# A change to a kernel

A Trainium2 kernel in Tile. Each change is traced through the code before it is run; then its result is given, and at the end why.

## The inputs

From the reference program:

~~~python
kernel_name = 'mk_adj_preln_d4_adj_128_7f21da'
~~~

The reference program's inputs, by name, type and shape:

~~~text
x: float32 [2708, 128]
adj: float32 [2708, 2708]
L0_gnn_weight: float32 [128, 128]
L0_gnn_att_src: float32 [1, 128]
L0_gnn_att_dst: float32 [1, 128]
L1_gnn_weight: float32 [128, 128]
L2_gnn_W_n: float32 [128, 128]
L2_gnn_b_n: float32 [128]
L2_gnn_W_c: float32 [128, 128]
L2_gnn_b_c: float32 [128]
L2_gnn_gamma: float32 [128]
L2_gnn_beta: float32 [128]
L3_gnn_W: float32 [128, 128]
L3_gnn_a: float32 [1, 256]
~~~

## The kernel

This version passes the check below. Parts that the changes do not touch are left out, as marked.

~~~python
from contextlib import ExitStack
import concourse.bass as bass
import concourse.tile as tile
from concourse import mybir
from concourse.masks import make_identity
from concourse._compat import with_exitstack
F32 = mybir.dt.float32
BF16 = mybir.dt.bfloat16
I32 = mybir.dt.int32
F32R = mybir.dt.float32r
AF = mybir.ActivationFunctionType
ALU = mybir.AluOpType
AX = mybir.AxisListType
@with_exitstack
def kernel_body(
    ctx: ExitStack,
    tc: tile.TileContext,
    x: bass.AP,
    adj: bass.AP,
    adj_t: bass.AP,
    w0: bass.AP,
    att_src: bass.AP,
# ... lines 23 to 33 left out
):
    nc = tc.nc
    P = 128
    N, D = x.shape
    assert D == P
    T = -(-N // P)
    TF = N // P
    NPAD = T * P
    TAIL = N - TF * P
    HALF = N // 2
    BW = 452
    CUTS = [0, BW, 2 * BW, HALF, HALF + BW, HALF + 2 * BW, N]
    BLK = list(zip(CUTS[:-1], CUTS[1:]))
    NB = len(BLK)
    NSTREAM, NKEEP = 4, 3
    E0 = [(c, min(c + 512, N)) for c in range(0, N, 512)]
    TILES = [range(c // P, min(c // P + 4, T)) for c, _ in E0]
    CUT = 3 * 512
    NLAST = 4
    def rows(t):
        return min(P, N - t * P)
    def fill(a, src, t):
        if rows(t) < P:
            nc.gpsimd.memset(a, 0.0)
        nc.sync.dma_start(a[: rows(t), :], src[t * P : t * P + rows(t), :])
        return a
    def cols(t):
        return slice(t * P, (t + 1) * P)
    def vcols(t):
        return slice(t * P, t * P + rows(t))
    dram = ctx.enter_context(tc.tile_pool(name="dram", bufs=1, space=bass.MemoryType.DRAM))
    const = ctx.enter_context(tc.tile_pool(name="const", bufs=1))
    big = ctx.enter_context(tc.tile_pool(name="big", bufs=1))
    small = ctx.enter_context(tc.tile_pool(name="small", bufs=2))
    stage = ctx.enter_context(tc.tile_pool(name="stage", bufs=4))
    ps_acc = ctx.enter_context(tc.tile_pool(name="ps_acc", bufs=1, space=bass.MemoryType.PSUM))
    ps = ctx.enter_context(tc.tile_pool(name="ps", bufs=2, space=bass.MemoryType.PSUM))
    def bank():
        return ps.tile([P, 512], F32, tag="bank", name="bank")
    def acc_bank(b):
        return ps_acc.tile([P, 512], F32, tag=f"acc{b}", name=f"acc{b}")
    xs = big.tile([P, T, D], F32, name="xs")
# ... lines 76 to 82 left out
    ident = const.tile([P, P], F32, name="ident")
    make_identity(nc, ident)
    ones = const.tile([P, P], F32, name="ones")
    nc.gpsimd.memset(ones, 1.0)
    neg_half = const.tile([P, T], F32, name="neg_half")
    nc.gpsimd.memset(neg_half, -0.5)
    def load(name, shape, src, queue):
        t = const.tile(shape, F32, name=name)
        queue.dma_start(t, src)
        return t
    def vectors(name, vs, queue):
        row = const.tile([len(vs), P], F32, name=name + "_r")
        for i, v in enumerate(vs):
            queue.dma_start(row[i : i + 1, :], v.rearrange("(o p) -> o p", o=1))
        p = bank()
        nc.tensor.transpose(p[:, : len(vs)], row, ident[: len(vs), : len(vs)])
        t = const.tile([P, len(vs)], F32, name=name)
        nc.vector.tensor_copy(t, p[:, : len(vs)])
        return t
    w0_sb = load("w0_sb", [P, P], w0, nc.scalar)
    att = vectors("att", (att_src[0], att_dst[0]), nc.scalar)
    def transposed(name, w):
        p = bank()
        nc.tensor.transpose(p[:, :P], w, ident)
        t = const.tile([P, P], F32, name=name)
        nc.vector.tensor_copy(t, p[:, :P])
        return t
    def with_scores(name, w_rhs, w_lhs, pair):
        e = const.tile([P, P + 2], F32, name=name)
        nc.vector.tensor_copy(e[:, :P], w_rhs)
        p = bank()
        nc.tensor.matmul(p[:, :2], w_lhs, pair, start=True, stop=True)
        nc.vector.tensor_copy(e[:, P:], p[:, :2])
        spread = const.tile([P, 2, P], F32, name=name + "_s")
        for i in range(2):
            nc.vector.tensor_copy(spread[:, i, :], e[:, P + i : P + i + 1].to_broadcast([P, P]))
        return e, spread
    w0_ext, w0_spread = with_scores("w0_ext", transposed("w0_t", w0_sb), w0_sb, att)
    hn = big.tile([P, T, D], F32, name="hn")
    hT = big.tile([P, NPAD], F32, name="hT")
    hs = big.tile([P, T, P + 2], F32, name="hs")
    yT = big.tile([P, NPAD], F32, name="yT")
    row_a = big.tile([P, NPAD], F32, name="row_a")
    row_b = big.tile([P, NPAD], F32, name="row_b")
    nc.gpsimd.memset(yT[:, N:], 0.0)
    def inv_sqrt(dst, src, add):
        n = src.shape[-1]
        s = small.tile([P, T], F32, tag="isq", name="isq")
        nc.vector.tensor_scalar_add(s[:, :n], src, add)
        nc.gpsimd.tensor_tensor(dst, s[:, :n], neg_half[:, :n], ALU.pow)
    st = big.tile([P, T, 6], F32, name="st")
    mv = big.tile([P, T, 2], F32, name="mv")
    rstd = big.tile([P, T], F32, name="rstd")
    shift = big.tile([P, T], F32, name="shift")
    def layernorm(b, dst, factor=None):
        ts = slice(TILES[b][0], TILES[b][-1] + 1)
# ... lines 139 to 145 left out
        for t in TILES[b]:
            nc.scalar.activation(
                dst[:, t, :], xs[:, t, :], AF.Relu, bias=shift[:, t : t + 1], scale=rstd[:, t : t + 1]
            )
    def turned(p, src, tiles, flat=None):
        for q, t in enumerate(tiles):
            nc.tensor.transpose(p[:, cols(q)], src[:, cols(t)] if flat else src[:, t, :], ident)
    def spans(b):
        lo = E0[b][0]
        return slice(lo, lo + len(TILES[b]) * P)
    def project(ext, t0, p):
        w = P + 2
        n = min(3, T - t0)
        for t in range(t0, t0 + n):
            nc.tensor.matmul(p[:, (t - t0) * w : (t - t0 + 1) * w], hT[:, cols(t)], ext, start=True, stop=True)
        nc.vector.tensor_copy(hs[:, t0 : t0 + n, :].rearrange("p t w -> p (t w)"), p[:, : n * w])
    def evacuate(b, dst, acc):
        lo, hi = E0[b]
        if b % 2:
            nc.vector.tensor_copy(dst[:, lo:hi], acc[:, : hi - lo])
        else:
            nc.scalar.copy(dst[:, lo:hi], acc[:, : hi - lo])
    def aggregate(stationary, moving, accs, start, stop, blocks=range(NB)):
        parts = stationary if isinstance(stationary, list) else [stationary]
        for b in blocks:
            lo, hi = E0[b]
            for i, w in enumerate(parts):
                nc.tensor.matmul(
                    accs[b][:, : hi - lo],
                    w,
                    moving[:, lo:hi],
                    start=start and i == 0,
                    stop=stop and i == len(parts) - 1,
                )
    def product(order, stationary, load, blocks, finish):
        accs = [acc_bank(b) for b in range(NB)]
        for i, t in enumerate(order[:-NLAST]):
            a = load(t)
            aggregate(stationary(t), a, accs, i == 0, False)
        last = [(t, load(t)) for t in order[-NLAST:]]
        for b in blocks:
            for t, a in last:
                aggregate(stationary(t), a, accs, False, t == order[-1], [b])
            finish(b, accs[b])
    with ExitStack() as stack:
        keep = stack.enter_context(tc.tile_pool(name="keep", bufs=1))
        stream = stack.enter_context(tc.tile_pool(name="stream", bufs=NSTREAM))
        ctx2 = stack.enter_context(ExitStack())
        kept = {}
        pools = [stream]
        edge_pool = tc.tile_pool(name="edge", bufs=3)
        edge = edge_pool.__enter__()
        def load_rows(src, t):
            if src is adj and t >= T - NKEEP:
                a = kept[t] = keep.tile([P, N], F32, tag=f"keep{t}", name=f"keep{t}")
            else:
                pool = pools[0]
                pools.append(pools.pop(0))
                a = pool.tile([P, N], F32, tag="a", name="a")
            return fill(a, src, t)
# ... lines 206 to 218 left out
        e_hi = const.tile([P, T], F32, name="e_hi")
        e_lo = const.tile([P, T], F32, name="e_lo")
        e_neg = const.tile([P, T], F32, name="e_neg")
# ... lines 222 to 224 left out
        pick = const.tile([P, len(E0), len(E0)], F32, name="pick")
# ... lines 226 to 228 left out
        deg = const.tile([P, T], F32, name="deg")
        nc.gpsimd.memset(deg, 0.0)
        accs = [acc_bank(b) for b in range(NB)]
        den = bank()
        ndone, held, waiting = 0, {}, []
        def degrees(t, a):
            row_sum = nc.scalar.activation(hT[:, :N], a, AF.Identity, accum_out=deg[:, t : t + 1])
            if t < 3:
                tc.keep_in_program_order(row_sum)
        for t in range(T):
# ... lines 239 to 241 left out
            for h, (h0, h1) in enumerate(((0, CUT), (CUT, N))):
                w = h1 - h0
                tau = edge.tile([P, w], F32, tag=f"tau{h}", name=f"tau{h}", bufs=3)
# ... lines 245 to 257 left out
                if t % 3 or t == TF:
                    for b in range(3 * h, 3 * h + 3):
# ... lines 260 to 267 left out
                        ndone += 1
            waiting.append((t, a))
            if t >= 3:
                degrees(*waiting.pop(0))
            if t == 6:
                w1_sb = load("w1_sb", [P, P], w1, nc.sync)
# ... lines 274 to 285 left out
        deg1 = const.tile([P, T], F32, name="deg1")
        nc.vector.tensor_scalar_add(deg1, deg, 1.0)
        dis = const.tile([P, T], F32, name="dis")
        inv_sqrt(dis, deg1, 1e-8)
        den_sb = small.tile([8, 512], F32, tag="den_sb", name="den_sb", bufs=1)
# ... lines 291 to 294 left out
        rden = small.tile([P, 4, 8], F32, tag="rden", name="rden", bufs=1)
# ... lines 296 to 309 left out
        more = ctx2.enter_context(tc.tile_pool(name="more", bufs=3))
        pools = [stream] * NSTREAM + [more] * 3
        rdeg = const.tile([P, T], F32, name="rdeg")
        nc.vector.scalar_tensor_tensor(rdeg, deg, 0.0, deg, ALU.is_equal, ALU.add)
        nc.vector.reciprocal(rdeg, rdeg)
        rdeg_d = dram.tile([NPAD], F32, name="rdeg_d")
        nc.scalar.dma_start(rdeg_d.rearrange("(t p) -> p t", p=P), rdeg)
        nc.scalar.dma_start(row_a[:, :N], rdeg_d[:N].partition_broadcast(P))
        def load_plus_one(t):
            a = load_rows(adj_t, t)
            r = rows(t)
            nc.vector.tensor_add(a[:r, vcols(t)], a[:r, vcols(t)], ident[:r, :r])
            return a
        h2 = hs[:, :, :P]
        def finish1(b, acc):
            evacuate(b, yT, acc)
            n = len(TILES[b])
            p = bank()
            o = stage.tile([P, 4, P], F32, tag="o", name="o", bufs=2)
            for q, t in enumerate(TILES[b]):
                nc.tensor.matmul(p[:, cols(q)], yT[:, cols(t)], w1_sb, start=True, stop=True)
            for q, t in enumerate(TILES[b]):
                nc.scalar.activation(o[:, q, :], p[:, cols(q)], AF.Relu, scale=dis[:, t : t + 1])
            ts = slice(TILES[b][0], TILES[b][-1] + 1)
            nc.vector.tensor_add(xs[:, ts, :], xs[:, ts, :], o[:, :n, :])
            layernorm(b, h2)
        product(list(range(T)), lambda t: hn[:, t, :], load_plus_one, [4, 5, 0, 1, 2, 3], finish1)
        bias = small.tile([P, 1], F32, tag="bias", name="bias")
        nc.vector.tensor_add(bias, vecs[:, 0:1], vecs[:, 1:2])
        st2 = small.tile([P, NB, 6], F32, tag="st2", name="st2", bufs=1)
        tot = small.tile([P, 8], F32, tag="tot", name="tot", bufs=1)
        turns = list(range(NB))
        low = const.tile([P, T], F32, name="low")
        nc.gpsimd.memset(low, 0.0)
        unchecked = []
        def low_bits(t, a):
            junk = (yT, row_b)[t % 2][:, :N]
            bits = junk.bitcast(I32)
            m = nc.vector.tensor_scalar(bits, a.bitcast(I32), 0xFFF, None, ALU.bitwise_and)
            n = nc.scalar.activation(junk, bits, AF.Identity, accum_out=low[:, t : t + 1])
            if len(unchecked) > 1:
                tc.keep_in_program_order(m)
                tc.keep_in_program_order(n)
        def load_with_turn(t):
            a = kept[t] if t in kept else load_rows(adj, t)
            unchecked.append((t, a))
            if 3 <= t < TF - 2 or t == TF:
                for _ in range(min(2, len(unchecked))):
                    low_bits(*unchecked.pop(0))
            if t not in kept and turns:
                b = turns.pop(0)
                p = bank()
                turned(p, h2, TILES[b])
                nc.vector.tensor_copy(hT[:, spans(b)], p[:, : len(TILES[b]) * P])
            return a
        def finish2(b, acc):
            lo, hi = E0[b]
            nc.vector.tensor_mul(yT[:, lo:hi], acc[:, : hi - lo], row_a[:, lo:hi])
            p = bank()
            nc.tensor.matmul(p[:, : hi - lo], wc_t, hT[:, lo:hi], start=True, stop=False)
            nc.tensor.matmul(p[:, : hi - lo], wn_t, yT[:, lo:hi], start=False, stop=True)
            nc.scalar.activation(row_b[:, lo:hi], p[:, : hi - lo], AF.Identity, bias=bias)
            nc.vector.bn_stats(st2[:, b, :], row_b[:, lo:hi])
        order2 = [TF - 2, TF - 1] + list(range(TF - 2)) + [TF]
        product(order2, lambda t: h2[:, t, :], load_with_turn, range(NB), finish2)
        assert not unchecked
        nc.vector.bn_aggr(tot[:, 0:2], st2)
        inv_sqrt(tot[:, 4:5], tot[:, 1:2], 1e-5)
        nc.vector.tensor_mul(tot[:, 5:6], vecs[:, 2:3], tot[:, 4:5])
        nc.vector.scalar_tensor_tensor(tot[:, 2:3], tot[:, 0:1], -1.0, tot[:, 5:6], ALU.mult, ALU.mult)
        nc.vector.tensor_add(tot[:, 6:7], tot[:, 2:3], vecs[:, 3:4])
    CH = P - 4
    NC = T
    NE = T
    NS = 2 * NE
    c_col, r_col = hs[:, :, P], hs[:, :, P + 1]
    xw_d = dram.tile([NPAD, D], F32, name="xw_d")
    pre_d = dram.tile([4 * NC, N], F32, name="pre_d")
    keepers = ctx.enter_context(tc.tile_pool(name="keepers", bufs=1))
    steps = ctx.enter_context(tc.tile_pool(name="steps", bufs=4))
    pools = [steps]
    def stream_rows(src, t):
        pool = pools[0]
        pools.append(pools.pop(0))
        return fill(pool.tile([P, N], F32, tag="rows", name="rows"), src, t)
    dflat = keepers.tile([P, max(2 * N, NS * P)], F32, name="dflat")
    dmat = dflat[:, : NS * P].rearrange("p (s q) -> p s q", q=P)
    xw_s = [keepers.tile([P, P], F32, name=f"xw{i}") for i in range(4)]
    xw_i = keepers.tile([P, NE], I32, name="xw_i")
    row_i = keepers.tile([P, NS], I32, name="row_i")
    pre_i = keepers.tile([P, NS], I32, name="pre_i")
    EVEN = CH // 16 * 16
    row_j = keepers.tile([16, NS], I32, name="row_j")
    c_rel = keepers.tile([P, NE], F32, name="c_rel")
    c_exp = keepers.tile([P, NE], F32, name="c_exp")
    r_exp = keepers.tile([P, T], F32, name="r_exp")
    flag = keepers.tile([1, 1], I32, name="flag")
    def gather(out, src, idx):
        return nc.gpsimd.indirect_dma_start(
            out=out,
            out_offset=None,
            in_=src,
            in_offset=bass.IndirectOffsetOnAxis(ap=idx, axis=0),
        )
    gathered_rows = [b[:, :N] for b in (hT, row_b, hs.rearrange("p t w -> p (t w)"), yT)]
    def high_bits(dst, src):
        nc.vector.tensor_scalar(dst.bitcast(I32), src.bitcast(I32), -4096, None, ALU.bitwise_and)
    def gather_rows(a, s):
        gather(a[:EVEN, :], adj_t[:, :], row_i[:EVEN, s : s + 1])
        return gather(a[EVEN:CH, :], adj_t[:, :], row_j[: CH - EVEN, s : s + 1])
    def fetch_xw(s):
        gather(xw_s[s % 4], xw_d[:, :], xw_i[:, s : s + 1])
    with tc.tile_pool(name="tab", bufs=1) as tab, tc.tile_pool(name="tabs", bufs=2) as tabs:
        def tt(name, shape, a, b, op, dtype=F32, tag=None):
            o = tab.tile(shape, dtype, tag=tag or name, name=name)
            nc.vector.tensor_tensor(o, a, b, op)
            return o
        def iota(name, shape, pattern, mult, base=0):
            o = const.tile(shape, F32, name=name)
            nc.gpsimd.iota(o, pattern, base=base, channel_multiplier=mult, allow_small_or_imprecise_dtypes=True)
            return o
        node = iota("node", [P, T], [[P, T]], 1)
        by_ch = iota("by_ch", [P, NC + 1], [[CH, NC + 1]], 0)
        by_p = iota("by_p", [P, NE + 1], [[P, NE + 1]], 0)
        lane = iota("lane", [P, P], [[1, P]], 0)
        part = iota("part", [P, 1], [[0, 1]], 1)
        tile_base = iota("tile_base", [P, T], [[P, T]], 0)
        valid = const.tile([P, T], F32, name="valid")
        nc.vector.tensor_scalar(valid, node, float(N), None, ALU.is_lt)
        far = const.tile([P, T], F32, name="far")
        nc.vector.tensor_scalar(far, valid, -1.0, 3.0e4, ALU.add, ALU.mult)
        ones_b = const.tile([P, P], BF16, name="ones_b")
        nc.vector.memset(ones_b, 1.0)
        before = const.tile([P, P], BF16, name="before")
        nc.vector.tensor_scalar(before, lane, part, None, ALU.is_gt)
        first = const.tile([P, P], F32, name="first")
        nc.vector.memset(first, 0.0)
        nc.vector.memset(first[0:1, :], 1.0)
        is_lo = const.tile([P, 1], F32, name="is_lo")
        is_hi = const.tile([P, 1], F32, name="is_hi")
        for o, m in ((0, is_lo), (1, is_hi)):
            nc.vector.tensor_scalar(m, part, float(CH + o), None, ALU.is_equal)
            two = const.tile([P, 1], F32, name=f"two{o}")
            nc.vector.tensor_scalar(two, part, float(CH + 2 + o), None, ALU.is_equal)
            nc.vector.tensor_add(m, m, two)
        slope_hi = const.tile([P, 1], F32, name="slope_hi")
        nc.vector.tensor_scalar(slope_hi, is_lo, -0.99, 1.0, ALU.mult, ALU.add)
        slope_lo = const.tile([P, 1], F32, name="slope_lo")
        nc.vector.tensor_scalar(slope_lo, is_hi, 0.99, 0.01, ALU.mult, ALU.add)
        tiny = const.tile([P, 1], F32, name="tiny")
        nc.vector.memset(tiny, 1e-18)
        r_of = tab.tile([P, T], F32, name="r_of")
        rowsum = tab.tile([P, T], F32, name="rowsum")
        nc.vector.memset(rowsum, 0.0)
        pick_b = const.tile([P, NB, NB], BF16, name="pick_b")
        nc.vector.tensor_copy(pick_b, pick)
        none_b = const.tile([P, NB], BF16, name="none_b")
# ... lines 467 to 472 left out
        for b in range(NB):
# ... lines 474 to 498 left out
            for c in range(new.start, new.stop, 3):
                m = min(3, new.stop - c)
                diag = tabs.tile([P, 4, P], F32, tag="diag", name="diag")
# ... lines 502 to 513 left out
        for c in range(0, T, 3):
            m = min(3, T - c)
            own = tabs.tile([P, 3, P], BF16, tag="own", name="own", bufs=1)
            tie = tabs.tile([P, 3, P], BF16, tag="tie", name="tie", bufs=1)
# ... lines 518 to 523 left out
            for q in range(m):
                t = c + q
                r = rows(t)
                if t:
                    bits = tabs.tile([P, N], BF16, tag="bits", name="bits")
# ... lines 529 to 541 left out
                nc.tensor.matmul(
                    rk[:NB, o : o + r], pick_b[:r, t // 4, :], own[:r, q, :r], start=False, stop=(t == T - 1)
                )
        rk_sb = tab.tile([8, 512], F32, name="rk_sb")
        nc.vector.tensor_copy(rk_sb[:NB], rk[:NB])
        p = bank()
        for q in range(4):
            nc.tensor.transpose(p[:, q * 8 : q * 8 + NB], rk_sb[:NB, cols(q)], ident[:NB, :NB])
        below = tab.tile([P, T], F32, name="below")
        nc.vector.tensor_sub(below, tile_base, rowsum)
        rank = tab.tile([P, T], F32, name="rank")
# ... lines 553 to 560 left out
        nc.vector.tensor_add(rank[:TAIL, TF:], below[:TAIL, TF:], counted[:TAIL, 5, TF - 20 : T - 20])
        negc = tt("negc", [P, T], far, c_col, ALU.subtract)
        nc.scalar.activation(r_exp, r_of, AF.Exp)
        r_low = tab.tile([P, T], F32, name="r_low")
        nc.scalar.activation(r_low, r_of, AF.Exp, scale=0.01)
        nc.vector.tensor_scalar_mul(row_a[:, :N], row_b[:, :N], -0.99)
        def over(x, n):
            return x[:, :, None].to_broadcast([P, T, n])
        def along(x, n):
            return x[:, None, :].to_broadcast([P, T, n])
        ge = tt("ge", [P, T, NC + 1], over(rank, NC + 1), along(by_ch, NC + 1), ALU.is_ge)
        wts = tab.tile([P, T, 2 * NC], F32, name="wts")
        lt = tt("lt", [P, T, NC], over(rank, NC), along(by_ch[:, :NC], NC), ALU.is_lt, tag="w3")
        nc.vector.tensor_mul(wts[:, :, :NC], lt, over(r_low, NC))
        nc.vector.tensor_mul(wts[:, :, NC:], ge[:, :, 1:], over(r_exp, NC))
        accs = [acc_bank(b) for b in range(3)]
        def sums(t):
            if t < NEARLY:
                a = early_rows[t]
                nc.sync.dma_start(a, adj_t[cols(t), :])
            else:
                a = stream_rows(adj_t, t)
            for b in range(3):
                for h in range(2):
                    lo, hi = BLK[b + 3 * h]
                    nc.tensor.matmul(
                        accs[b][64 * h : 64 * h + 2 * NC, : hi - lo],
                        wts[:, t, :],
                        a[:, lo:hi],
                        start=(t == 0),
                        stop=(t == T - 1),
                    )
        early_rows = [dflat[:, :N], dflat[:, N : 2 * N], hn.rearrange("p t d -> p (t d)")[:, :N], yT[:, :N]]
        NEARLY = len(early_rows)
        for t in range(NEARLY):
            sums(t)
        ohc = tt("ohc", [P, T, NC], ge[:, :, :NC], ge[:, :, 1:], ALU.subtract)
        nth = tab.tile([P, T], F32, name="nth")
        nc.vector.tensor_reduce(nth, ge[:, :, 1:NC], AX.X, ALU.add)
        slot = tab.tile([P, T], F32, name="slot")
        nc.vector.scalar_tensor_tensor(slot, nth, float(-CH), rank, ALU.mult, ALU.add)
        def pieces(name, x, n):
            out = []
            for i in range(n):
                h = tab.tile([P, T], BF16, name=f"{name}{i}")
                nc.vector.tensor_copy(h, x)
                out.append(h)
                if i < n - 1:
                    rest = tab.tile([P, T], F32, name=f"{name}r{i}")
                    nc.vector.tensor_sub(rest, x, h)
                    x = rest
            return out
        def placed(name, onehot, lanes, groups, p):
            w = len(sum(groups, [])) * NC
            hs_ = lanes[:, : T * P].rearrange("p (t q) -> p t q", q=P)
            nc.vector.tensor_tensor(hs_, along(lane, P), over(slot, P), ALU.is_equal)
            lo = 0 if name == "k" else 5 * NC * T
            rhs = row_b.bitcast(BF16)[:, lo : lo + T * w].rearrange("p (t s) -> p t s", s=w)
            for i, v in enumerate(sum(groups, [])):
                nc.vector.tensor_mul(rhs[:, :, i * NC : (i + 1) * NC], onehot, over(v, NC))
            for t in range(T):
                nc.tensor.matmul(p[:, :w], hs_[:, t, :], rhs[:, t, :], start=(t == 0), stop=(t == T - 1))
        def joined(dst, p, at, n):
            if n == 1:
                nc.vector.tensor_copy(dst, p[:, at * NC : (at + 1) * NC])
            else:
                nc.vector.tensor_reduce(
                    dst, p[:, at * NC : (at + n) * NC].rearrange("p (i b) -> p b i", b=NC), AX.X, ALU.add
                )
        node_v = tt("node_v", [P, T], node, valid, ALU.mult)
        node_p = pieces("node_p", node_v, 2)
        r_p = pieces("r_p", r_of, 3)
# ... lines 633 to 635 left out
        ktab = tab.tile([P, 2 * NC], F32, name="ktab")
# ... lines 637 to 640 left out
        edges = tab.tile([P, NC], F32, name="edges")
        nc.vector.tensor_copy(edges, p[:, :NC])
        gej = tab.tile([P, T, NC + 1], F32, name="gej")
# ... lines 644 to 650 left out
        many = tab.tile([P, NC], F32, name="many")
# ... lines 652 to 662 left out
        def row(name, n=NC):
            return tab.tile([P, n], F32, name=name)
        def square(x):
            return x[:, :, None].to_broadcast([P, NC, NC])
        def square_t(x):
            return x[:, None, :].to_broadcast([P, NC, NC])
        def gathered(name, m, x):
            v = tt("sq_v", [P, NC, NC], m, square_t(x), ALU.mult, tag="w3")
            o = row(name)
            nc.vector.tensor_reduce(o, v, AX.X, ALU.add)
            return o
        def sums_before(name, x):
            o = row(name)
            nc.vector.tensor_tensor_scan(o, ones[:, :NC], x, 0.0, ALU.mult, ALU.add)
            nc.vector.tensor_sub(o, o, x)
            return o
# ... lines 679 to 714 left out
        ahead = tt("ahead", [P, NC, NC], square(key), square_t(key), ALU.is_gt, tag="ohc")
# ... lines 716 to 738 left out
        at = row("at", T)
# ... lines 740 to 770 left out
        sel = yT[:, : NS * NC].rearrange("p (e h b) -> p e h b", h=2, b=NC)
        sel_v = yT[:, NS * NC : 2 * NS * NC].rearrange("p (e h b) -> p e h b", h=2, b=NC)
        nc.vector.tensor_tensor(sel[:, :, 1, :], square(lane[:, 1 : NE + 1]), square_t(order), ALU.is_equal)
        early = tt("early", [P, NE, NC], square(lane[:, :NE]), square_t(order), ALU.is_ge, tag="w3")
        nc.vector.tensor_mul(early, early, square_t(n_own))
        at_e = row("at_e")
        nc.vector.tensor_reduce(at_e, early, AX.X, ALU.add)
        nc.vector.scalar_tensor_tensor(at_e, lane[:, :NE], float(P), at_e, ALU.mult, ALU.subtract)
        row_end = row("row_end")
        nc.vector.tensor_scalar(t_key, inrow, -1.0, -far_down, ALU.add, ALU.mult)
        nc.vector.tensor_add(row_beg, row_beg, t_key)
        nc.vector.tensor_add(row_end, row_beg, many)
# ... lines 783 to 785 left out
        def pick(name, x):
            nc.vector.tensor_mul(sel_v, sel, x[:, None, None, :].to_broadcast([P, NE, 2, NC]))
            o = tab.tile([P, NE, 2], F32, name=name)
            nc.vector.tensor_reduce(o, sel_v, AX.X, ALU.add)
            return o
        nc.vector.tensor_copy(row_i, pick("row_f", ktab[:, NC:]).rearrange("p e h -> p (e h)"))
        nc.scalar.dma_start(row_j[: CH - EVEN, :], row_i[EVEN:CH, :])
        chunk = pick("chunk", lane[:, :NC])
        up = tab.tile([P, 1], F32, name="up")
# ... lines 795 to 797 left out
        second = tab.tile([P, NE], F32, name="second")
# ... lines 799 to 801 left out
        c_two = tab.tile([P, NE, 2], F32, name="c_two")
        gone = row("gone")
        nc.vector.tensor_mul(gone, c_tab, second)
        nc.vector.tensor_sub(c_two[:, :, 0], c_tab, gone)
        nc.vector.scalar_tensor_tensor(c_two[:, :, 0], second, -3.0e4, c_two[:, :, 0], ALU.mult, ALU.add)
        nc.vector.tensor_scalar(second, second, -1.0, 3.0e4, ALU.add, ALU.mult)
        nc.vector.tensor_add(c_two[:, :, 1], gone, second)
        c_two = c_two.rearrange("p e h -> p (e h)")
        for h in range(2):
            gather_rows(gathered_rows[h], h)
        r_hi = row("r_hi", NS)
        nc.vector.tensor_scalar(r_hi, r_step, slope_hi, None, ALU.mult)
        r_lo = row("r_lo", NS)
        nc.vector.tensor_scalar(r_lo, r_step, slope_lo, None, ALU.mult)
        FIRST = 28
        def densities(s0):
            n = min(4, NS - s0)
            diag = tabs.tile([P, 4, P], F32, tag="diag", name="diag")
            z = dmat[:, s0 : s0 + n, :]
            lower = tabs.tile([P, 4, P], F32, tag="lower", name="lower", bufs=1)
            nc.vector.tensor_tensor(
                diag[:, :n],
                ident[:, None, :].to_broadcast([P, n, P]),
                c_two[:, s0 : s0 + n, None].to_broadcast([P, n, P]),
                ALU.mult,
            )
            p = bank()
            nc.tensor.matmul(
                p[:, : n * P], ones, diag[:, :n].rearrange("p s q -> p (s q)"), start=True, stop=True
            )
            for q in range(n):
                s = s0 + q
                nc.scalar.activation(z[:, q, :], p[:, cols(q)], AF.Exp, bias=r_hi[:, s : s + 1], scale=slope_hi)
                nc.scalar.activation(lower[:, q, :], p[:, cols(q)], AF.Exp, bias=r_lo[:, s : s + 1], scale=slope_lo)
            nc.vector.tensor_max(z, z, lower[:, :n])
        for s0 in range(0, FIRST, 4):
            densities(s0)
        low_all = tab.tile([P, 1], F32, name="low_all")
        nc.vector.tensor_reduce(low_all, low, AX.X, ALU.add)
        p = acc_bank(4)
        nc.tensor.matmul(p[:1, :1], low_all, ones[:, 0:1], start=True, stop=True)
        flag_f = tab.tile([1, 1], F32, name="flag_f")
        nc.vector.tensor_scalar(flag_f, p[:1, :1], 0.0, None, ALU.is_gt)
        nc.vector.tensor_copy(flag, flag_f)
        for t in range(NEARLY, T):
            sums(t)
        for s0 in range(FIRST, NS, 4):
            densities(s0)
        flat = hn.rearrange("p t d -> p (t d)")
        pre_hi = yT[:, :HALF]
        pre_lo = yT[:, HALF : 2 * HALF]
        with tc.high_priority():
            for b in range(3):
                lo, hi = BLK[b]
                nc.scalar.copy(flat[: 2 * NC, lo:hi], accs[b][: 2 * NC, : hi - lo])
                nc.vector.tensor_copy(flat[64 : 64 + 2 * NC, lo:hi], accs[b][64 : 64 + 2 * NC, : hi - lo])
                w = 64 + 2 * NC
                high_bits(pre_hi[:w, lo:hi], flat[:w, lo:hi])
                nc.vector.tensor_sub(pre_lo[:w, lo:hi], flat[:w, lo:hi], pre_hi[:w, lo:hi])
            for o, part_sb in ((0, pre_hi), (2 * NC, pre_lo)):
                for h, queue in enumerate((nc.sync, nc.scalar)):
                    queue.dma_start(
                        pre_d[o : o + 2 * NC, h * HALF : (h + 1) * HALF], part_sb[64 * h : 64 * h + 2 * NC, :HALF]
                    )
    def fetch(s, a=None):
        a = gathered_rows[s % 4] if a is None else a
        if s >= 2:
            one = gather_rows(a, s)
            if s < 4:
                tc.keep_in_program_order(one)
        gather(a[CH:, :], pre_d[:, :], pre_i[: P - CH, s : s + 1])
        return a
    ahead = {s: fetch(s) for s in range(4)}
    def rest(exact, stack3):
        rows_of = dict(ahead)
        accs = [acc_bank(b) for b in range(NB)]
        done = {}
        def spread_values(s):
            xw, e = done.pop(s)
            for b, (lo, hi) in enumerate(E0):
                m = nc.tensor.matmul(accs[b][:, : hi - lo], xw, e[:, lo:hi], start=(s == 0), stop=(s == NE - 1))
                tc.keep_in_program_order(m)
        def halved(a):
            r = steps.tile([P, N], F32R, tag="rows", name="rows")
            tc.keep_in_program_order(nc.vector.tensor_copy(r, a))
            return r
        with tc.tile_pool(name="att", bufs=2) as attp:
            terms = {}
            def prepare(s, h):
                if s >= NE:
                    return
                q = 2 * s + h
                if not exact:
                    a = rows_of.pop(q) if q in rows_of else fetch(q)
                    terms.setdefault(s, []).append((dmat[:, q, :], a))
                    return
                if q in rows_of:
                    r = halved(rows_of.pop(q))
                else:
                    r = fetch(q, steps.tile([P, N], F32R, tag="rows", name="rows"))
                d_hi = attp.tile([P, P], F32R, tag=f"d_hi{h}", name="d_hi")
                d_lo = attp.tile([P, P], F32R, tag=f"d_lo{h}", name="d_lo")
                tc.keep_in_program_order(nc.vector.tensor_copy(d_hi, dmat[:, q, :]))
                tc.keep_in_program_order(nc.vector.tensor_sub(d_lo, dmat[:, q, :], d_hi))
                terms.setdefault(s, []).extend([(d_hi, r), (d_lo, r)])
            for h in range(2):
                prepare(0, h)
            for s in range(NE):
                if s >= 3:
                    fetch_xw(s)
                xw = xw_s[s % 4]
                tc.keep_in_program_order(nc.vector.tensor_scalar_mul(xw, xw, c_exp[:, s : s + 1]))
                e = attp.tile([P, N], F32, tag="e", name="e")
                ln = attp.tile([P, N], F32, tag="ln", name="ln", bufs=1)
                tc.keep_in_program_order(
                    nc.vector.tensor_scalar(e, row_a[:, :N], c_rel[:, s : s + 1], 0.0, ALU.add, ALU.max)
                )
                prepare(s + 1, 0)
                products = terms.pop(s)
                beg = 0
                for b, (lo, hi) in enumerate(E0):
                    num = bank()
                    for i, (d, a) in enumerate(products):
                        m = nc.tensor.matmul(
                            num[:, : hi - lo], d, a[:, lo:hi], start=(i == 0), stop=(i == len(products) - 1)
                        )
                        tc.keep_in_program_order(m)
                    nc.scalar.activation(ln[:, lo:hi], num[:, : hi - lo], AF.Ln, bias=tiny)
                    if b in (2, 4, 5):
                        tc.keep_in_program_order(nc.vector.tensor_sub(e[:, beg:hi], e[:, beg:hi], ln[:, beg:hi]))
                        beg = hi
                prepare(s + 1, 1)
                nc.scalar.activation(e, e, AF.Exp)
                again = attp.tile([P, 1], F32, tag="again", name="again")
                tc.keep_in_program_order(nc.scalar.activation(again, tiny, AF.Ln))
                done[s] = (xw, e)
                if s:
                    spread_values(s - 1)
            spread_values(NE - 1)
        scale = small.tile([P, T], F32, tag="scale", name="scale")
        nc.vector.scalar_tensor_tensor(scale, deg, 0.0, r_exp, ALU.not_equal, ALU.mult)
        if exact:
            split = stack3.enter_context(tc.tile_pool(name="split", bufs=1))
            y_hi = split.tile([P, T, D], F32R, name="y_hi")
            y_lo = split.tile([P, T, D], F32R, name="y_lo")
        for b in range(NB):
            evacuate(b, yT, accs[b])
            p = bank()
            turned(p, yT, TILES[b], True)
            for q, t in enumerate(TILES[b]):
                nc.vector.tensor_scalar_mul(hn[:, t, :], p[:, cols(q)], scale[:, t : t + 1])
            if exact:
                ts = slice(TILES[b][0], TILES[b][-1] + 1)
                nc.vector.tensor_copy(y_hi[:, ts, :], hn[:, ts, :])
                nc.vector.tensor_sub(y_lo[:, ts, :], hn[:, ts, :], y_hi[:, ts, :])
        def finish3(b, acc):
            evacuate(b, yT, acc)
            p = bank()
            turned(p, yT, TILES[b], True)
            t0 = TILES[b][0]
            f = len([t for t in TILES[b] if t < TF])
            nc.vector.tensor_add(
                xs[:, t0 : t0 + f, :].rearrange("p t d -> p (t d)"),
                xs[:, t0 : t0 + f, :].rearrange("p t d -> p (t d)"),
                p[:, : f * P],
            )
            nc.sync.dma_start(
                out[t0 * P : (t0 + f) * P, :].rearrange("(t p) d -> p t d", p=P), xs[:, t0 : t0 + f, :]
            )
            if f < len(TILES[b]):
                nc.vector.tensor_add(xs[:TAIL, TF, :], xs[:TAIL, TF, :], p[:TAIL, cols(f)])
                nc.sync.dma_start(out[TF * P :, :], xs[:TAIL, TF, :])
        def y_of(t):
            return [y_hi[:, t, :], y_lo[:, t, :]] if exact else [hn[:, t, :]]
        with tc.tile_pool(name="late", bufs=1 if exact else 3) as late:
            pools[:] = [steps] * 4 + [late] * 3
            spare = gathered_rows[:3]
            def load_halved(t):
                a = spare[t % 4] if t % 4 < 3 else late.tile([P, N], F32, tag="rows", name="rows")
                return halved(fill(a, adj_t, t))
            product(
                list(range(T)),
                y_of,
                load_halved if exact else lambda t: stream_rows(adj_t, t),
                range(NB),
                finish3,
            )
    some_low = nc.values_load(flag[0:1, 0:1], min_val=0, max_val=1, skip_runtime_bounds_check_because="0 or 1")
    with tc.If(some_low > 0) as general:
        with ExitStack() as s3:
            rest(False, s3)
    with general.Else():
        with ExitStack() as s3:
            rest(True, s3)
_INS = [
    "x", "adj", "adj_t", "L0_gnn_weight", "L0_gnn_att_src", "L0_gnn_att_dst", "L1_gnn_weight", "L2_gnn_W_n",
    "L2_gnn_b_n", "L2_gnn_W_c", "L2_gnn_b_c", "L2_gnn_gamma", "L2_gnn_beta", "L3_gnn_W", "L3_gnn_a",
]
_OUTS = [((2708, 128), "float32")]
def kernel(**inputs):
    import numpy as _np
    import concourse.bacc as _bacc
    import concourse.tile as _tile
    from concourse import mybir as _mybir
    from concourse.bass_utils import run_bass_kernel_spmd as _run
    nc = _bacc.Bacc("TRN2", target_bir_lowering=False, num_devices=1)
    inputs = dict(inputs, adj_t=_np.asarray(inputs["adj"]).T)
    arrays, args = {}, []
    for name in _INS:
        a = _np.ascontiguousarray(inputs[name])
        arrays[f"in_{name}_dram"] = a
        args.append(nc.dram_tensor(f"in_{name}_dram", a.shape, _mybir.dt.from_np(a.dtype), kind="ExternalInput").ap())
    for i, (shape, dtype) in enumerate(_OUTS):
        dt = _mybir.dt.from_np(_np.dtype(dtype))
        args.append(nc.dram_tensor(f"out_{i}_dram", shape, dt, kind="ExternalOutput").ap())
    with _tile.TileContext(nc) as tc:
        kernel_body(tc, *args)
    r = _run(nc, [arrays], core_ids=[0])
    got = tuple(r.results[0][f"out_{i}_dram"] for i in range(len(_OUTS)))
    return got[0]
~~~

## The check

Each version is built for the chip and then run in the instruction-level simulator with its race detector on. The run must end, and the outputs must be finite and agree with the reference within bounds. A version can fail by a data race, a semaphore race, a deadlock, NaN or inf, wrong values, a read of memory that it has not written, or a refusal by the build. The simulator fills memory that was never written with NaN and refuses most reads of bytes that still belong to an earlier tile. Tile gives a tile its slot at its first write; tiles of one tag take their slots in the order in which the code first writes them, while other ready work may be reordered; a deadlock over slots is found when the kernel is built.

## Change 1, to the kernel above

~~~diff
--- before.py
+++ after.py
@@ -387,11 +387,6 @@
     pre_d = dram.tile([4 * NC, N], F32, name="pre_d")
     keepers = ctx.enter_context(tc.tile_pool(name="keepers", bufs=1))
     steps = ctx.enter_context(tc.tile_pool(name="steps", bufs=4))
-    pools = [steps]
-    def stream_rows(src, t):
-        pool = pools[0]
-        pools.append(pools.pop(0))
-        return fill(pool.tile([P, N], F32, tag="rows", name="rows"), src, t)
     dflat = keepers.tile([P, max(2 * N, NS * P)], F32, name="dflat")
     dmat = dflat[:, : NS * P].rearrange("p (s q) -> p s q", q=P)
     xw_s = [keepers.tile([P, P], F32, name=f"xw{i}") for i in range(4)]
@@ -411,12 +406,14 @@
             in_=src,
             in_offset=bass.IndirectOffsetOnAxis(ap=idx, axis=0),
         )
-    gathered_rows = [b[:, :N] for b in (hT, row_b, hs.rearrange("p t w -> p (t w)"), yT)]
+    def regained(name, dtype):
+        return big.tile([P, N], dtype, tag=name, name=name)
     def high_bits(dst, src):
         nc.vector.tensor_scalar(dst.bitcast(I32), src.bitcast(I32), -4096, None, ALU.bitwise_and)
     def gather_rows(a, s):
         gather(a[:EVEN, :], adj_t[:, :], row_i[:EVEN, s : s + 1])
-        return gather(a[EVEN:CH, :], adj_t[:, :], row_j[: CH - EVEN, s : s + 1])
+        gather(a[EVEN:CH, :], adj_t[:, :], row_j[: CH - EVEN, s : s + 1])
+        return a
     def fetch_xw(s):
         gather(xw_s[s % 4], xw_d[:, :], xw_i[:, s : s + 1])
     with tc.tile_pool(name="tab", bufs=1) as tab, tc.tile_pool(name="tabs", bufs=2) as tabs:
@@ -575,23 +572,27 @@
         nc.vector.tensor_mul(wts[:, :, NC:], ge[:, :, 1:], over(r_exp, NC))
         accs = [acc_bank(b) for b in range(3)]
         def sums(t):
+            r = rows(t)
             if t < NEARLY:
                 a = early_rows[t]
-                nc.sync.dma_start(a, adj_t[cols(t), :])
+            elif t in LATER:
+                a = regained(LATER[t], F32)
             else:
-                a = stream_rows(adj_t, t)
+                a = steps.tile([P, N], F32, tag="rows", name="rows")
+            nc.sync.dma_start(a[:r, :], adj_t[t * P : t * P + r, :])
             for b in range(3):
                 for h in range(2):
                     lo, hi = BLK[b + 3 * h]
                     nc.tensor.matmul(
                         accs[b][64 * h : 64 * h + 2 * NC, : hi - lo],
-                        wts[:, t, :],
-                        a[:, lo:hi],
+                        wts[:r, t, :],
+                        a[:r, lo:hi],
                         start=(t == 0),
                         stop=(t == T - 1),
                     )
         early_rows = [dflat[:, :N], dflat[:, N : 2 * N], hn.rearrange("p t d -> p (t d)")[:, :N], yT[:, :N]]
         NEARLY = len(early_rows)
+        LATER = {NEARLY + 4: "hs", T - 3: "hT", T - 2: "row_b"}
         for t in range(NEARLY):
             sums(t)
         ohc = tt("ohc", [P, T, NC], ge[:, :, :NC], ge[:, :, 1:], ALU.subtract)
@@ -807,8 +808,6 @@
         nc.vector.tensor_scalar(second, second, -1.0, 3.0e4, ALU.add, ALU.mult)
         nc.vector.tensor_add(c_two[:, :, 1], gone, second)
         c_two = c_two.rearrange("p e h -> p (e h)")
-        for h in range(2):
-            gather_rows(gathered_rows[h], h)
         r_hi = row("r_hi", NS)
         nc.vector.tensor_scalar(r_hi, r_step, slope_hi, None, ALU.mult)
         r_lo = row("r_lo", NS)
@@ -845,6 +844,7 @@
         nc.vector.tensor_copy(flag, flag_f)
         for t in range(NEARLY, T):
             sums(t)
+        fetched = {s: gather_rows(steps.tile([P, N], F32, tag="rows", name="rows"), s) for s in range(4)}
         for s0 in range(FIRST, NS, 4):
             densities(s0)
         flat = hn.rearrange("p t d -> p (t d)")
@@ -863,17 +863,14 @@
                     queue.dma_start(
                         pre_d[o : o + 2 * NC, h * HALF : (h + 1) * HALF], part_sb[64 * h : 64 * h + 2 * NC, :HALF]
                     )
-    def fetch(s, a=None):
-        a = gathered_rows[s % 4] if a is None else a
-        if s >= 2:
-            one = gather_rows(a, s)
-            if s < 4:
-                tc.keep_in_program_order(one)
+    def carry(s, a):
         gather(a[CH:, :], pre_d[:, :], pre_i[: P - CH, s : s + 1])
         return a
-    ahead = {s: fetch(s) for s in range(4)}
+    def fetch(s):
+        return carry(s, gather_rows(steps.tile([P, N], F32, tag="rows", name="rows"), s))
+    fetched = {s: carry(s, a) for s, a in fetched.items()}
     def rest(exact, stack3):
-        rows_of = dict(ahead)
+        rows_of = dict(fetched)
         accs = [acc_bank(b) for b in range(NB)]
         done = {}
         def spread_values(s):
@@ -881,34 +878,33 @@
             for b, (lo, hi) in enumerate(E0):
                 m = nc.tensor.matmul(accs[b][:, : hi - lo], xw, e[:, lo:hi], start=(s == 0), stop=(s == NE - 1))
                 tc.keep_in_program_order(m)
-        def halved(a):
-            r = steps.tile([P, N], F32R, tag="rows", name="rows")
-            tc.keep_in_program_order(nc.vector.tensor_copy(r, a))
-            return r
         with tc.tile_pool(name="att", bufs=2) as attp:
             terms = {}
-            def prepare(s, h):
-                if s >= NE:
-                    return
-                q = 2 * s + h
-                if not exact:
-                    a = rows_of.pop(q) if q in rows_of else fetch(q)
-                    terms.setdefault(s, []).append((dmat[:, q, :], a))
-                    return
-                if q in rows_of:
-                    r = halved(rows_of.pop(q))
-                else:
-                    r = fetch(q, steps.tile([P, N], F32R, tag="rows", name="rows"))
-                d_hi = attp.tile([P, P], F32R, tag=f"d_hi{h}", name="d_hi")
-                d_lo = attp.tile([P, P], F32R, tag=f"d_lo{h}", name="d_lo")
+            def fetch_step(s):
+                for q in (2 * s, 2 * s + 1):
+                    if s < NE and q not in rows_of:
+                        rows_of[q] = fetch(q)
+            def halved(q):
+                a = rows_of.pop(q)
+                r = regained(("hs", "hT", "row_b", "yT")[q % 4], F32R)
+                m = nc.scalar.copy(r, a) if q % 2 else nc.vector.tensor_copy(r, a)
+                tc.keep_in_program_order(m)
+                return r
+            def densities_of(q):
+                d_hi = attp.tile([P, P], F32R, tag=f"d_hi{q % 2}", name="d_hi")
+                d_lo = attp.tile([P, P], F32R, tag=f"d_lo{q % 2}", name="d_lo")
                 tc.keep_in_program_order(nc.vector.tensor_copy(d_hi, dmat[:, q, :]))
                 tc.keep_in_program_order(nc.vector.tensor_sub(d_lo, dmat[:, q, :], d_hi))
-                terms.setdefault(s, []).extend([(d_hi, r), (d_lo, r)])
-            for h in range(2):
-                prepare(0, h)
+                return [d_hi, d_lo]
+            nc.scalar.preload_act_table_set("natural_log_exp_and_others")
+            if exact:
+                moving = {q: halved(q) for q in range(2)}
+                weights = {q: densities_of(q) for q in range(2)}
             for s in range(NE):
                 if s >= 3:
                     fetch_xw(s)
+                if exact:
+                    fetch_step(s + 2)
                 xw = xw_s[s % 4]
                 tc.keep_in_program_order(nc.vector.tensor_scalar_mul(xw, xw, c_exp[:, s : s + 1]))
                 e = attp.tile([P, N], F32, tag="e", name="e")
@@ -916,8 +912,13 @@
                 tc.keep_in_program_order(
                     nc.vector.tensor_scalar(e, row_a[:, :N], c_rel[:, s : s + 1], 0.0, ALU.add, ALU.max)
                 )
-                prepare(s + 1, 0)
-                products = terms.pop(s)
+                halves = (2 * s, 2 * s + 1)
+                if exact:
+                    products = [(d, moving[q]) for q in halves for d in weights[q]]
+                    if s + 1 < NE:
+                        weights = {q + 2: densities_of(q + 2) for q in halves}
+                else:
+                    products = [(dmat[:, q, :], rows_of.pop(q)) for q in halves]
                 beg = 0
                 for b, (lo, hi) in enumerate(E0):
                     num = bank()
@@ -926,14 +927,17 @@
                             num[:, : hi - lo], d, a[:, lo:hi], start=(i == 0), stop=(i == len(products) - 1)
                         )
                         tc.keep_in_program_order(m)
-                    nc.scalar.activation(ln[:, lo:hi], num[:, : hi - lo], AF.Ln, bias=tiny)
+                    tc.keep_in_program_order(
+                        nc.scalar.activation(ln[:, lo:hi], num[:, : hi - lo], AF.Ln, bias=tiny)
+                    )
                     if b in (2, 4, 5):
                         tc.keep_in_program_order(nc.vector.tensor_sub(e[:, beg:hi], e[:, beg:hi], ln[:, beg:hi]))
                         beg = hi
-                prepare(s + 1, 1)
-                nc.scalar.activation(e, e, AF.Exp)
-                again = attp.tile([P, 1], F32, tag="again", name="again")
-                tc.keep_in_program_order(nc.scalar.activation(again, tiny, AF.Ln))
+                if not exact:
+                    fetch_step(s + 2)
+                elif s + 1 < NE:
+                    moving = {q + 2: halved(q + 2) for q in halves}
+                tc.keep_in_program_order(nc.scalar.activation(e, e, AF.Exp))
                 done[s] = (xw, e)
                 if s:
                     spread_values(s - 1)
@@ -943,21 +947,23 @@
         if exact:
             split = stack3.enter_context(tc.tile_pool(name="split", bufs=1))
             y_hi = split.tile([P, T, D], F32R, name="y_hi")
-            y_lo = split.tile([P, T, D], F32R, name="y_lo")
+            y_lo = big.tile([P, T, D], F32R, tag="hn", name="y_lo")
+        y_t = big.tile([P, NPAD], F32, tag="yT", name="yT")
         for b in range(NB):
-            evacuate(b, yT, accs[b])
+            evacuate(b, y_t, accs[b])
             p = bank()
-            turned(p, yT, TILES[b], True)
+            turned(p, y_t, TILES[b], True)
             for q, t in enumerate(TILES[b]):
-                nc.vector.tensor_scalar_mul(hn[:, t, :], p[:, cols(q)], scale[:, t : t + 1])
-            if exact:
-                ts = slice(TILES[b][0], TILES[b][-1] + 1)
-                nc.vector.tensor_copy(y_hi[:, ts, :], hn[:, ts, :])
-                nc.vector.tensor_sub(y_lo[:, ts, :], hn[:, ts, :], y_hi[:, ts, :])
+                y, by = p[:, cols(q)], scale[:, t : t + 1]
+                if exact:
+                    nc.vector.tensor_scalar_mul(y_hi[:, t, :], y, by)
+                    nc.vector.scalar_tensor_tensor(y_lo[:, t, :], y, by, y_hi[:, t, :], ALU.mult, ALU.subtract)
+                else:
+                    nc.vector.tensor_scalar_mul(hn[:, t, :], y, by)
         def finish3(b, acc):
-            evacuate(b, yT, acc)
+            evacuate(b, y_t, acc)
             p = bank()
-            turned(p, yT, TILES[b], True)
+            turned(p, y_t, TILES[b], True)
             t0 = TILES[b][0]
             f = len([t for t in TILES[b] if t < TF])
             nc.vector.tensor_add(
@@ -973,19 +979,21 @@
                 nc.sync.dma_start(out[TF * P :, :], xs[:TAIL, TF, :])
         def y_of(t):
             return [y_hi[:, t, :], y_lo[:, t, :]] if exact else [hn[:, t, :]]
-        with tc.tile_pool(name="late", bufs=1 if exact else 3) as late:
-            pools[:] = [steps] * 4 + [late] * 3
-            spare = gathered_rows[:3]
-            def load_halved(t):
-                a = spare[t % 4] if t % 4 < 3 else late.tile([P, N], F32, tag="rows", name="rows")
-                return halved(fill(a, adj_t, t))
-            product(
-                list(range(T)),
-                y_of,
-                load_halved if exact else lambda t: stream_rows(adj_t, t),
-                range(NB),
-                finish3,
-            )
+        with tc.tile_pool(name="late", bufs=2) as late:
+            def spare(t, dtype):
+                if t % 5 < 3:
+                    return regained(("hs", "hT", "row_b")[t % 5], dtype)
+                return late.tile([P, N], dtype, tag="rows", name="rows")
+            def load_rows(t):
+                if not exact and t % 9 >= 4:
+                    return fill(spare(t % 9 - 4, F32), adj_t, t)
+                a = fill(steps.tile([P, N], F32, tag="rows", name="rows"), adj_t, t)
+                if exact:
+                    r = spare(t, F32R)
+                    tc.keep_in_program_order(nc.vector.tensor_copy(r, a))
+                    return r
+                return a
+            product(list(range(T)), y_of, load_rows, range(NB), finish3)
     some_low = nc.values_load(flag[0:1, 0:1], min_val=0, max_val=1, skip_runtime_bounds_check_because="0 or 1")
     with tc.If(some_low > 0) as general:
         with ExitStack() as s3:
~~~

### Trace

1. The hunks in order. Numbers: N=2708, T=22, TF=21, TAIL=20, NPAD=2816, CH=124, EVEN=112, NE=22, NS=44, NEARLY=4, E0[5]=(2560, 2708), TILES[5]={20, 21}.
- Hunk 1 removes `pools` and `stream_rows`.
- Hunk 2 replaces `gathered_rows` by `regained`: new `[P, N]` tiles in `big` (bufs=1) under a given tag; `gather_rows` returns `a`.
- Hunk 3: `sums` loads and multiplies only `:r` rows; LATER = {8: "hs", 19: "hT", 20: "row_b"}; other tiles take `steps` tag "rows" (4 slots).
- Hunk 4 removes the two early gathers into hT and row_b.
- Hunk 5 adds four gathers into "rows" tiles after the last `sums`.
- Hunk 6: `carry` and `fetch`, always F32 "rows" tiles.
- Hunk 7: `halved` writes F32R tiles under tags hs, hT, row_b, yT; `densities_of`; a table preload; `fetch_step(s + 2)`.
- Hunks 8 and 9: `products` from `moving` and `weights`; order marks on Ln and Exp; `again` removed.
- Hunk 10: `y_lo` under tag "hn"; new `y_t` of `[P, NPAD]` under tag "yT"; `y_hi`, `y_lo` formed from PSUM.
- Hunk 11: `late` has bufs=2; `spare` and `load_rows` feed `product`.

2. `sums` on the tail. At t=21, r=20: the DMA writes `a[:20, :]`, rows 2688 to 2707, and the matmul reads `wts[:20, 21, :]` and `a[:20, lo:hi]`. The dropped memset of `fill` is covered, since nothing reads past partition 19. The output keeps its 44 partitions at 0 and 64 and its start flags.

3. Do the LATER tiles wait on readers that wait on them? The t=8 tile needs the old hs released. Its printed readers include `negc = tt(..., far, c_col, ...)`; row_b is read by `tensor_scalar_mul(row_a[:, :N], row_b[:, :N], -0.99)` and by the `rhs` of `placed`. All stand before `for t in range(NEARLY, T): sums(t)`. After that loop no printed line names the old hs, hT or row_b. The left-out lines all precede the loop, so no cycle shows.

4. Slots of "rows", exact branch. Tiles q=0..3 are written by `gather_rows` on partitions 0 to 123 and by `carry` on 124 to 127, which covers all 128. They fill the four slots once the matmuls of `sums` 16, 17, 18 and 21 finish. `halved(0)` and `halved(1)` free two slots, so at s=0 `fetch_step(2)` places q=4, 5. At s=1, q=6, 7 need q=2, 3 released; `halved` reads them at the end of s=0. At s=10, q=24, 25 follow `halved(20)` and `halved(21)`, issued at the end of s=9. At s=19, q=42, 43 are the last; s=20 fails `s < NE`. Within this branch, each slot's last read precedes its next request in program order.

5. The regained ring. q%4 gives hs, hT for even s and row_b, yT for odd s. `halved(q + 2)` at the end of s takes the tags last read by the matmuls of s-1. `halved(3)` takes tag yT after the old yT's readers, the `pre_d` DMAs, which `carry` already needs. `d_hi0` has two slots: weights for s+1 reuse the slot of s-1, whose matmuls came earlier. In the general branch `fetch_step(s + 2)` follows the matmuls of s, which free q=2s and 2s+1. No cycle appears in either branch.

6. Legality. `nc.scalar.copy(r, a)` writes an F32R tile from ScalarE, and `preload_act_table_set` is new; the Trainium skill does not say whether either call is accepted, though its page "ScalarE: Activation LUTs" lists that set as holding exp and ln. The new `scalar_tensor_tensor` has one PSUM tensor input `y`, and `by` and `y_hi[:, t, :]` start at partition 0. Removing `again` removes no data dependency: nothing read it. Tags keep their sizes, the largest new tile being 11264 bytes under tags already that large; `late` goes from 1 to 2 slots of 10832 bytes in exact and from 3 to 2 in general. The total cannot be formed with allocations left out.

7. `y_lo` under tag "hn". The old hn is last read in the exact branch's past by `high_bits` and `tensor_sub` on `flat`, and exact no longer names `hn`. Each `y_lo[:, t, :]` is written on 128 partitions for t in every TILES[b] before `product`. The value y·by − y_hi matches the old split.

8. Who writes `y_t[:, N:]`? The old code cleared those columns once with `nc.gpsimd.memset(yT[:, N:], 0.0)`, under the old tile. `y_t` is a new tile, and its only writer is `evacuate`, which writes `dst[:, lo:hi]`. For b=0 to 4 that is 512 columns each, and `turned` reads exactly those. For b=5 the write covers columns 2560 to 2707. `turned(p, y_t, TILES[5], True)` reads `src[:, cols(20)]`, 2560 to 2687, then `src[:, cols(21)]`, 2688 to 2815. Columns 2708 to 2815, bytes 10832 to 11263 of each partition, have no writer under `y_t`. In the general branch they still belong to the first yT tile. In the exact branch the intervening `regained("yT")` tiles span only 10832 bytes, so the last writer is again the old memset. The line `y_t = big.tile(...)` is outside `if exact`, so whichever branch runs makes this read. The bytes hold zeros, but they belong to an earlier tile, and the simulator refuses most reads of such bytes.

9. After that point. `finish3` repeats the same read at b=5. In exact, the last four loads t=18..21 use late, late, hs, hT, four distinct slots. In general, t%9 is 0..3 there, four `steps` slots. `product` holds all four without a slot cycle, and `fill` still clears the tail tile.

10. Weighing. No slot cycle or race follows from the printed lines. The build questions of step 6 come earliest but rest on nothing printed. The transpose of `y_t[:, cols(21)]` reads 108 columns that `y_t` never wrote, on every schedule and in both branches. The forecast is a refused read of another tile's bytes at b=5 of the loop after the attention steps.

Verdict before the run: it reads memory that it has not written, or goes out of bounds (chance of passing: 6 in 100).

### Result

The version deadlocked.

~~~text
DeadlockException: Deadlock detected!
Tile rows_3010 (needed by I-3013, InstDMACopy from kernel.py::403) is waiting for a slot of tag 'rows' (without tag= or offset=, a tile's tag is its name) of pool 'steps' (bufs=4); all of that tag's slots are held by rows_2847, rows_2854, rows_2861, rows_2868.
Tile hs_4445 (needed by I-4446, InstDMACopy from kernel.py::58) is waiting for a slot of tag 'hs' (without tag= or offset=, a tile's tag is its name) of pool 'big' (bufs=1); all of that tag's slots are held by hs_4373.
Tile hT_4453 (needed by I-4454, InstDMACopy from kernel.py::58) is waiting for a slot of tag 'hT' (without tag= or offset=, a tile's tag is its name) of pool 'big' (bufs=1); all of that tag's slots are held by hT_4381.
Tile row_b_4461 (needed by I-4462, InstDMACopy from kernel.py::58) is waiting for a slot of tag 'row_b' (without tag= or offset=, a tile's tag is its name) of pool 'big' (bufs=1); all of that tag's slots are held by row_b_4389.
If the tiles on a line above must be live at the same time, raise bufs= for their tag or give some of them another tag.
  line 1025, in kernel: with _tile.TileContext(nc) as tc:
~~~

## Trying a fix

The first message line concerns `steps` tag "rows": four slots are held by rows_2847, rows_2854, rows_2861 and rows_2868, and rows_3010, first written by a gather, waits. Those four are likely q=0 to 3 of `fetched`, placed before `tc.If`. `rows_of = dict(fetched)` uses them in the If body and again in the Else body, so their release cannot come inside the first body. There `fetch_step(2)` asks for q=4 and needs one. The `fetched` line sets it off; the hs, hT and row_b waits, in the final `product`, follow from the stall. One cure is that each branch own its slots, with the four fetches inside `rest`. `hn` has a related crossing: general uses the outer tile, exact claims its tag. Step 8's unwritten `y_t[:, N:]` also needs its zeros.

~~~diff
--- before.py
+++ after.py
@@ -845,5 +845,4 @@
         for t in range(NEARLY, T):
             sums(t)
-        fetched = {s: gather_rows(steps.tile([P, N], F32, tag="rows", name="rows"), s) for s in range(4)}
         for s0 in range(FIRST, NS, 4):
             densities(s0)
@@ -869,7 +868,6 @@
     def fetch(s):
         return carry(s, gather_rows(steps.tile([P, N], F32, tag="rows", name="rows"), s))
-    fetched = {s: carry(s, a) for s, a in fetched.items()}
     def rest(exact, stack3):
-        rows_of = dict(fetched)
+        rows_of = {s: fetch(s) for s in range(4)}
         accs = [acc_bank(b) for b in range(NB)]
         done = {}
@@ -949,5 +947,8 @@
             y_hi = split.tile([P, T, D], F32R, name="y_hi")
             y_lo = big.tile([P, T, D], F32R, tag="hn", name="y_lo")
+        else:
+            y_all = big.tile([P, T, D], F32, tag="hn", name="y_all")
         y_t = big.tile([P, NPAD], F32, tag="yT", name="yT")
+        nc.gpsimd.memset(y_t[:, N:], 0.0)
         for b in range(NB):
             evacuate(b, y_t, accs[b])
@@ -960,5 +961,5 @@
                     nc.vector.scalar_tensor_tensor(y_lo[:, t, :], y, by, y_hi[:, t, :], ALU.mult, ALU.subtract)
                 else:
-                    nc.vector.tensor_scalar_mul(hn[:, t, :], y, by)
+                    nc.vector.tensor_scalar_mul(y_all[:, t, :], y, by)
         def finish3(b, acc):
             evacuate(b, y_t, acc)
@@ -979,5 +980,5 @@
                 nc.sync.dma_start(out[TF * P :, :], xs[:TAIL, TF, :])
         def y_of(t):
-            return [y_hi[:, t, :], y_lo[:, t, :]] if exact else [hn[:, t, :]]
+            return [y_hi[:, t, :], y_lo[:, t, :]] if exact else [y_all[:, t, :]]
         with tc.tile_pool(name="late", bufs=2) as late:
             def spare(t, dtype):
~~~

Each branch now places q=0 to 3 in four free slots and releases two before q=4 and 5 are due. The outer `hn` ends before the If, and both branches claim its tag anew. The memset gives `turned` its last 108 columns. No tag grows, so space stays as it was. The remaining risks are a fault in the exact branch that the deadlock hid, such as an ordering mark or the float32r split, and a left-out line that still uses an old tile. Chance of passing: 77 in 100.

The patched version passed the check.

The run confirms that the build ends and the check passes in the simulator; the patched version was not run on a chip. The fault is cured, since each branch now owns its "rows" tiles. Given up is the fetch of q=0 to 3 ahead of the `If`. The `y_all` tile and the memset were not tested alone, so the need for either is not proven.

## Why change 1 failed

The deciding rule is that a tile written before a `tc.If` and read inside it, here in both branches, keeps its slot until the whole `If` with its `Else` ends. For the first branch it follows from the message read against the code.

In the kernel before the change, `ahead` also crossed the `If`, but it held views of tiles that already existed, and `fetch` without a tile argument wrote into those same views. So no slot was requested behind them in the general branch.

Step 8 traced a separate point, which is no part of the deadlock: no line of change 1 writes columns 2708 to 2815 under `y_t`, and the zeros there were written under an earlier tile.

On a chip. The build stops while the instructions are being ordered, so no program exists and nothing reaches a chip.

The trace in hindsight. Step 5 went wrong: "In the general branch `fetch_step(s + 2)` follows the matmuls of s, which free q=2s and 2s+1." That holds from s=2 on, for tiles made inside the branch, but not for q=0..3. Steps 4 and 5 treated each branch as the only reader of those tiles. Step 4's counts hold for tiles made inside the exact branch, but not for q=0..3: these keep their slots until the whole `If` ends, so `halved` frees none of them there either. Step 5's closing "No cycle appears in either branch" is false for the exact branch as well as for the general branch.

Step 9's "`product` holds all four without a slot cycle" is false in the general branch too: the loads at t=18..21 ask for four "rows" slots of `steps`, which q=0..3 hold through that whole branch. Step 10's "No slot cycle or race follows from the printed lines" is false.

The read of `y_t[:, cols(21)]` in step 8 was not run in the failing version, as the build stopped first. The patched version clears `y_t[:, N:]` before that read, so the passing run does not show what the check would have said without it.

To carry over. When pool tiles are first written before a `tc.If` and the `Else` branch, or code after it, still reads them, count their slots as held through both branches. Then check that any new tile of that tag in either branch still finds a free slot.
